# A change to a kernel

A Trainium2 kernel in Tile. Each change is traced through the code before it is run; then its result is given, and at the end why.

## The inputs

The reference program's inputs, by name, type and shape:

~~~text
x: float32 [12500, 128]
src: int32 [212500]
dst: int32 [212500]
edge_weight: float32 [212500]
L0_gnn_W1: float32 [128, 64]
L0_gnn_a_src1: float32 [64]
L0_gnn_a_dst1: float32 [64]
L0_gnn_b1: float32 [64]
L0_gnn_W2: float32 [64, 128]
L0_gnn_a_src2: float32 [128]
L0_gnn_a_dst2: float32 [128]
L0_gnn_b2: float32 [128]
L1_gnn_Wq: float32 [128, 128]
L1_gnn_bq: float32 [128]
L1_gnn_Wk: float32 [128, 128]
L1_gnn_bk: float32 [128]
L1_gnn_Wv: float32 [128, 128]
L1_gnn_bv: float32 [128]
L1_gnn_Wskip: float32 [128, 128]
L1_gnn_bskip: float32 [128]
L1_gnn_Wo: float32 [128, 128]
L1_gnn_bo: float32 [128]
L1_gnn_g1: float32 [128]
L1_gnn_b1: float32 [128]
L1_gnn_Wf1: float32 [128, 512]
L1_gnn_bf1: float32 [512]
L1_gnn_Wf2: float32 [512, 128]
L1_gnn_bf2: float32 [128]
L1_gnn_g2: float32 [128]
L1_gnn_b2: float32 [128]
L2_gnn_Wm: float32 [257, 128]
L2_gnn_bm: float32 [128]
L2_gnn_W1: float32 [256, 128]
L2_gnn_b1: float32 [128]
L2_gnn_W2: float32 [128, 128]
L2_gnn_b2: float32 [128]
~~~

## The kernel

This version passes the check below. Parts that the changes do not touch are left out, as marked.

~~~python
from contextlib import ExitStack
import concourse.bass as bass
import concourse.tile as tile
from concourse import mybir
from concourse.bass import ds
from concourse.masks import make_identity
from concourse._compat import with_exitstack
F32 = mybir.dt.float32
I32 = mybir.dt.int32
BF16 = mybir.dt.bfloat16
F8 = mybir.dt.float8e4
AF = mybir.ActivationFunctionType
ALU = mybir.AluOpType
AX = mybir.AxisListType
SPQ = mybir.EngineType.SP
ACTQ = mybir.EngineType.Activation
N = 12500
E = 212500
P = 128
T = (N + P - 1) // P
NP = T * P
LAST = N - (T - 1) * P
D = 128
HID = 64
H = 8
HD = D // H
FF = 512
CH = (E + P - 1) // P
U = 17
GS = 3
NG = (U + GS - 1) // GS
WB, WF = 3, 3
VW = U + WB + WF
EW = VW * P
RC = (CH + P - 1) // P
CP = RC * P
assert U * T >= CH
K = 16
SP_ = 125
SF = E // SP_
W = 340
# ... lines 42 to 47 stand in the diff
FAR = 255.0
LN_EPS = 1e-5
SM_EPS = 1e-16
@with_exitstack
def gnn_kernel(ctx, tc, a, out):
    nc = tc.nc
    V, S, GP, PE, SY = nc.vector, nc.scalar, nc.gpsimd, nc.tensor, nc.sync
    PSUM = bass.MemoryType.PSUM
    dram = ctx.enter_context(tc.tile_pool(name="dram", bufs=1, space=bass.MemoryType.DRAM))
    const = ctx.enter_context(tc.tile_pool(name="const", bufs=1))
    psp = tc.tile_pool(name="ps", bufs=2, space=PSUM)
    ps_now = psp.__enter__(), {"mm": 2, "b": 2, "t": 2, "h": 2}
    src_e = dram.tile([EP, 1], F32, name="src_e")
    ew_e = dram.tile([EP, 1], F32, name="ew_e")
    dst_e = dram.tile([EP, 1], F32, name="dst_e")
    firsts_d = dram.tile([NB, 1], F32, name="firsts_d")
    list_d = dram.tile([T, 1], I32, name="list_d")
    gen_d = dram.tile([NP, XW], F32, name="gen_d")
    nf_d = dram.tile([5, P], BF16, name="nf_d")
    ww_d = dram.tile([3, D], BF16, name="ww_d")
    feat_d = dram.tile([T, 5, EW], BF16, name="feat_d")
    last_d = dram.tile([T, 5, EW], BF16, name="last_d")
    ewf_d = dram.tile([3, CP * P], BF16, name="ewf_d")
    first_d = dram.tile([1, (CP + 16) * P], BF16, name="first_d")
    xd = dram.tile([NP, D], F32, name="xd")
    x2d = dram.tile([NP, 2 * D], F32, name="x2d")
    st_d = dram.tile([T, P, VW * P], F8, name="st_d")
    se_d = dram.tile([T, P, VW * P], F8, name="se_d")
    t1 = dram.tile([NP, HID + 2], F32, name="t1")
# ... lines 77 to 81 left out
    ident = const.tile([P, P], F32, name="ident")
    make_identity(nc, ident)
    ones = const.tile([P, P], F32, name="ones")
    V.memset(ones, 1.0)
    eps = const.tile([P, 1], F32, name="eps")
    V.memset(eps, LN_EPS)
    jslot_i = const.tile([P, K], I32, name="jslot_i")
    GP.iota(jslot_i, pattern=[[1, K]], base=0, channel_multiplier=0)
    jslot = const.tile([P, K], F32, name="jslot")
    V.tensor_copy(jslot, jslot_i)
    nid_i = const.tile([P, T], I32, name="nid_i")
    GP.iota(nid_i, pattern=[[P, T]], base=0, channel_multiplier=1)
    nid = const.tile([P, T], F32, name="nid")
    V.tensor_copy(nid, nid_i)
    AD = const.tile([P, T], F32, name="AD")
    MX = const.tile([P, T], F32, name="MX")
    RS = const.tile([P, T], F32, name="RS")
    NM = const.tile([P, T], F32, name="NM")
    IDX = const.tile([P, CP], I32, name="IDX")
    FIRST = const.tile([P, CP], BF16, name="FIRST")
    ADX = const.tile([P, T, 3, 2], BF16, name="ADX")
    FLAG = const.tile([P, T], I32, name="FLAG")
    LIST = const.tile([1, T], I32, name="LIST")
    NOV = const.tile([1, 1], I32, name="NOV")
    NCH = const.tile([1, T], I32, name="NCH")
    ROWG = const.tile([P, T], F32, name="ROWG")
    DEGG = const.tile([P, T], F32, name="DEGG")
    def psum(shape, tag, name):
        pool, banks = ps_now
# ... lines 111 to 117 stand in the diff
    def line(ap):
        return ap.rearrange("(o n) -> o n", o=1)
    def col(name):
        return load(name, [P, 1], a[name].rearrange("(p o) -> p o", o=1))
    def row(name):
        n = a[name].shape[0]
        return load(name, [P, n], a[name].partition_broadcast(P))
    w1x = const.tile([P, HID + 2], F32, name="w1x")
    w2x = const.tile([HID, D + 2], F32, name="w2x")
    avs = {}
    for wx, cols, n in ((w1x, HID, "1"), (w2x, D, "2")):
        S.dma_start(wx[:, :cols], a["L0_gnn_W" + n])
        avs[n] = const.tile([cols, 2], F32, name="av" + n)
# ... lines 131 to 213 stand in the diff
            b = pool.tile(shape, BF16, name=f"{name}b{i}")
            S.copy(b, x)
            parts.append(b)
            if i < 2:
                V.tensor_tensor(x, x, b, ALU.subtract)
        return parts
    def square(pool, x, shape, name):
        i = x
        V.tensor_tensor(i, x, x, ALU.mult)
        yield
        hi = pool.tile(shape, BF16, name=name + "hi")
        S.copy(hi, i)
        yield
        lo = pool.tile(shape, BF16, name=name + "lo")
        V.tensor_tensor(lo, i, hi, ALU.subtract)
        yield
        return hi, lo
    blocks = dst_e[0:E, :].rearrange("(b w) o -> b (w o)", w=W)
    def lower(pool, first, target, n, name):
        j1 = pool.tile([n, NB], F32, name=name + "j1")
        nblk = pool.tile([n, 1], F32, name=name + "nb")
        V.tensor_scalar(j1, first[:n, :], target, None, op0=ALU.is_lt, op1=ALU.add,
                        accum_out=nblk)
        blk = pool.tile([n, 1], F32, name=name + "bk")
        V.tensor_scalar(blk, nblk, -1.0, 0.0, op0=ALU.add, op1=ALU.max)
        blk_i = pool.tile([n, 1], I32, name=name + "bi")
        V.tensor_copy(blk_i, blk)
        db = pool.tile([n, W], F32, name=name + "db")
        GP.indirect_dma_start(out=db, out_offset=None, in_=blocks,
                              in_offset=bass.IndirectOffsetOnAxis(ap=blk_i[:, 0:1], axis=0))
        j2 = pool.tile([n, W], F32, name=name + "j2")
        within = pool.tile([n, 1], F32, name=name + "wi")
        V.tensor_scalar(j2, db, target, None, op0=ALU.is_lt, op1=ALU.add, accum_out=within)
        r = pool.tile([n, 1], F32, name=name + "rw")
        V.scalar_tensor_tensor(r, blk, float(W), within, op0=ALU.mult, op1=ALU.add)
        return r
    NF = const.tile([5, P], BF16, name="NF")
    WW = const.tile([9, D], BF16, name="WW")
    B3 = const.tile([3, 5 * D], BF16, name="B3")
    ones3 = const.tile([3, P], BF16, name="ones3")
    V.memset(ones3, 1.0)
    def chunks(out, x, on):
        o = out.rearrange("p (r b) -> p r b", b=RC)
        for b0 in range(0, RC, 4):
            n = min(4, RC - b0)
            px = psum([P, 4, P], "b", "px")
            for b in range(n):
                PE.transpose(px[:, b, :], x[:, (b0 + b) * P:(b0 + b + 1) * P], ident)
            yield
            on(o[:, :, b0:b0 + n].rearrange("p r b -> p b r"), px[:, :n, :])
    def small_rows(rp):
        ni_ = rp.tile([1, P], I32, name="ni_")
        GP.iota(ni_, pattern=[[1, P]], base=0, channel_multiplier=0)
        n_ = rp.tile([1, P], F32, name="n_")
        V.tensor_copy(n_, ni_)
        m2 = rp.tile([1, P], BF16, name="m2")
        V.tensor_scalar_mul(m2, n_, -2.0)
        hi, lo = yield from square(rp, n_, [1, P], "n2")
        o1 = rp.tile([1, P], BF16, name="o1")
        V.memset(o1, 1.0)
# ... lines 274 to 279 stand in the diff
            SY.dma_start(WW[3 * i:3 * i + 3, :],
# ... lines 281 to 325 stand in the diff
        V.tensor_scalar_mul(tn1, tn, -1.0)
        tn2 = wp.tile([P, 1], F32, name="tn2")
# ... lines 328 to 344 stand in the diff
        yield
        flag = wp.tile([1, T], F32, name="flag")
        V.tensor_copy(flag, p2[:1, :T])
        zr = wp.tile([1, T], F32, name="zr")
        V.memset(zr, 0.0)
        ord_ = wp.tile([1, T], F32, name="ord_")
        V.tensor_tensor_scan(ord_, flag, zr, 0.0, op0=ALU.add, op1=ALU.add)
        V.tensor_copy(NOV, ord_[:, T - 1:T])
        at = wp.tile([1, T], F32, name="at")
        V.scalar_tensor_tensor(at, flag, -float(2 * T), ord_, op0=ALU.mult, op1=ALU.add)
        V.tensor_scalar_add(at, at, float(2 * T - 1))
        yield
        pfl = psum([P, P], "mm", "pfl")
        PE.matmul(pfl[:, :T], ones[0:1, :], flag, start=True, stop=True)
        p3 = psum([P, P], "mm", "p3")
        PE.transpose(p3[:T, 0:1], at, ident[0:1, 0:1])
        yield
        V.tensor_copy(FLAG, pfl[:, :T])
        at_i = wp.tile([T, 1], I32, name="at_i")
        V.tensor_copy(at_i, p3[:T, 0:1])
        GP.indirect_dma_start(out=list_d, in_=tid, in_offset=None,
                              out_offset=bass.IndirectOffsetOnAxis(ap=at_i[:, 0:1], axis=0),
                              bounds_check=T - 1, oob_is_err=False)
        SY.dma_start(LIST, list_d.rearrange("(p t) c -> p (t c)", p=1))
        yield
        yield from chunks(IDX, sd, V.tensor_copy)
        ch = wp.tile([P, RC * P], F32, name="ch")
        V.tensor_tensor(ch, dd[:, 1:], dd[:, :RC * P], ALU.not_equal)
        yield
        yield from chunks(FIRST, ch, S.copy)
        m = wp.tile([P, RC * P], BF16, name="m")
        S.mul(m, ch, -BIG)
        SY.dma_start(first_d[0, P:(CP + 1) * P].rearrange("(p f) -> p f", p=P), m)
        yield
        dl = w
        V.tensor_scalar(dl, w, tn1[:T, :], FAR, op0=ALU.add, op1=ALU.min)
        V.tensor_scalar_max(dl, dl, -1.0)
        yield
        xb = wp.tile([T, EW], BF16, name="xb")
        S.copy(xb, dl)
        SY.dma_start(feat_d[:, 2, :], xb)
        hi, lo = yield from square(wp, dl, [T, EW], "q")
# ... lines 387 to 395 stand in the diff
        st = dp.tile([P, GT, V.BN_STATS_DIM], F32, name="st")
        for j in range(GT):
            V.bn_stats(st[:, j, :], x[:, j, :])
        yield
        mv = dp.tile([P, GT, V.BN_AGGR_DIM], F32, name="mv")
        for j in range(GT):
            V.bn_aggr(mv[:, j, :], st[:, j, :])
        yield
        rs = RS[:, at]
# ... lines 405 to 407 left out
        V.scalar_tensor_tensor(NM[:, at], mv[:, :, 0], -1.0, rs, op0=ALU.mult, op1=ALU.mult)
        yield
        pm = psum([P, 512], "h", "pm")[:, :GT * (HID + 2)].rearrange("p (t c) -> p t c", t=GT)
        for j0, n in ((0, 4), (4, GT - 4)):
            h = dp.tile([P, 4, D], F32, name="h")
            for j in range(n):
                t = t0 + j0 + j
# ... lines 415 to 417 left out
            pt = psum([P, 4, P], "t", "pt")
            for j in range(n):
                PE.transpose(pt[:, j, :], h[:, j, :], ident)
            yield
            hT = dp.tile([P, 4, P], F32, name="hT")
            (V.tensor_copy if j0 else S.copy)(hT[:, :n, :], pt[:, :n, :])
            yield
            for j in range(n):
                PE.matmul(pm[:, j0 + j, :], hT[:, j, :], w1x, start=True, stop=True)
            yield
        r = dp.tile([P, GT, HID + 2], F32, name="r")
        V.memset(r[:, :, HID:HID + 1], 1.0)
        S.copy(r[:, :, :HID], pm[:, :, :HID])
        V.tensor_copy(AM[:, at, :], pm[:, :, HID:])
        yield
        V.tensor_copy(r[:, :, HID + 1:], AM[:, at, 0:1])
        SY.dma_start(t1[t0 * P:(t0 + GT) * P, :].rearrange("(t p) c -> p t c", p=P), r)
        yield
    def logits_of_loops(dp):
        V.tensor_copy(AD, AM[:, :, 1])
        e0 = dp.tile([P, T], F32, name="e0")
        V.tensor_add(e0, AM[:, :, 0], AD)
        V.scalar_tensor_tensor(MX, e0, 0.2, e0, op0=ALU.mult, op1=ALU.max)
        am = dp.tile([P, T, 2], F32, name="am")
        V.tensor_copy(am[:, :, 0], AD)
        V.tensor_copy(am[:, :, 1], MX)
        for i in range(3):
# ... lines 445 to 523 stand in the diff
        st = w_([P, V.BN_STATS_DIM], "st")
        V.bn_stats(st, src)
        mv = w_([P, V.BN_AGGR_DIM], "mv")
        V.bn_aggr(mv, st)
        yield
        S.activation(rs, mv[:, 1:2], AF.Sqrt, bias=eps)
        yield
        V.reciprocal(rs, rs)
        V.tensor_scalar(nm, mv[:, 0:1], rs, -1.0, op0=ALU.mult, op1=ALU.mult)
# ... lines 533 to 535 left out
        S.activation(h, x, AF.Relu, bias=NM[:, t:t + 1], scale=RS[:, t:t + 1])
        return h
    def pre(t, x):
        yield from norm(x, RS[:, t:t + 1], NM[:, t:t + 1])
# ... lines 540 to 542 left out
    def features(src, t, c=D):
        x = w_([P, c], "x", 4)
        if src is not a["x"] or t < T - 1:
            SY.dma_start(x, src[rows(t), :])
# ... lines 547 to 550 left out
    def transposed(src, cols=D):
        pt = psum([P, 512], "mm", "pt")
# ... lines 553 to 569 left out
    def gat_begin(t, hT, wx, c, table):
        pm = psum([P, 512], "mm", "pm")
        PE.matmul(pm[:, :c + 2], hT, wx, start=True, stop=True)
        yield
        r = w_([P, D + 2], "gr")
        S.copy(r[:, :c], pm[:, :c])
# ... lines 576 to 586 left out
        V.tensor_copy(ADX[:, t, 0, :], am)
        V.tensor_tensor(rest, am, ADX[:, t, 0, :], ALU.subtract)
        V.tensor_copy(ADX[:, t, 1, :], rest)
        V.tensor_tensor(ADX[:, t, 2, :], rest, ADX[:, t, 1, :], ALU.subtract)
    def gat_end(r, c, bias):
        z = w_([P, 1], "z")
        V.tensor_scalar_add(z, r[:, c:c + 1], SM_EPS)
        V.reciprocal(z, z)
        o = w_([P, D], "go")
        V.scalar_tensor_tensor(o[:, :c], r[:, :c], z, bias, op0=ALU.mult, op1=ALU.add)
        return o[:, :c]
    psp.__exit__(None, None, None)
    def after_gat1(t, r, x):
        o = gat_end(r, HID, b01)
        S.activation(o, o, AF.Relu)
        yield
        oT = yield from transposed(o, HID)
        yield from gat_begin(t, oT, w2x, D, t2)
    def after_gat2(t, r, x):
        o = gat_end(r, D, b02)
        xx = w_([P, 2 * D], "xx")
        V.tensor_add(xx[:, :D], x, o)
        V.tensor_add(xx[:, D:], xx[:, :D], bn2)
        SY.dma_start(x2d[rows(t), :], xx)
        yield
        hT = yield from transposed((yield from pre(t, xx[:, :D])))
        pm = psum([P, 512], "mm", "pm")
        PE.matmul(pm[:, :3 * D], hT, wqkv, start=True, stop=False)
        PE.matmul(pm[:, :3 * D], ones3, B3[:, :3 * D], start=False, stop=True)
        yield
        q3 = work.tile([P, 3 * D], BF16, name="q3_")
        q, rest = pm[:, :D], w_([P, D], "rest")
        S.copy(q3[:, :D], q)
        r = w_([P, D + XW], "kv")
        S.copy(r[:, :D], pm[:, D:2 * D])
        v = r[:, D:].rearrange("p (h d) -> p h d", h=H)
        S.copy(v[:, :, :HD], pm[:, 2 * D:3 * D].rearrange("p (h d) -> p h d", h=H))
        V.memset(v[:, :, HD:], 1.0)
# ... lines 625 to 632 left out
    def after_attn(t, r, x):
# ... lines 634 to 642 left out
        pt = psum([P, 512], "mm", "pt")
# ... lines 644 to 657 left out
        S.activation(y, po, AF.Identity, bias=nm, scale=rs)
        yield
        pt = psum([P, 512], "mm", "pt")
# ... lines 661 to 665 left out
        pf = psum([P, FF // P, P], "mm", "pf")
# ... lines 667 to 674 left out
        PE.matmul(p2, yT, ident, start=True, stop=False)
# ... lines 676 to 682 left out
        S.activation(u, p2, AF.Identity, bias=nm2, scale=rs2)
# ... lines 684 to 740 left out
    def listed(table, c, begin, chunk, wid, ew=False, dt=F32):
        with tc.tile_pool(name="loop", bufs=1) as lp, tc.tile_pool(name="edge", bufs=1) as ed:
# ... lines 743 to 749 left out
            at = lp.tile([P, 1], F32, name="l_at")
# ... lines 751 to 755 left out
            n_over = nc.values_load(NOV[0:1, 0:1], min_val=0, max_val=T)
# ... lines 757 to 794 left out
    def gat_listed(table, c):
        def begin(t, st):
            h, m, s, acc, ad, res = (st[k] for k in ("h", "m", "s", "acc", "ad", "res"))
            SY.dma_start(h[:, :c + 2], table[ds(t * P, P), :])
            V.tensor_copy(ad, AD[:, ds(t, 1)])
            V.tensor_copy(acc[:, :c], h[:, :c])
            V.memset(s[:, 0:1], 1.0)
            V.tensor_copy(m[:, 0:1], MX[:, ds(t, 1)])
            def end():
                V.tensor_copy(res[:, :c], acc[:, :c])
                V.tensor_copy(res[:, c:c + 1], s[:, 0:1])
            return end
        def chunk(g, mk, ng, st):
            m, s, acc, ad, ed = (st["m"][:, 0:1], st["s"][:, 0:1], st["acc"][:, :c], st["ad"],
                                 st["ed"])
            e = ed.tile([P, K], F32, name="e")
            V.tensor_scalar(e, g[:, :, c + 1], ad, None, op0=ALU.add)
            V.scalar_tensor_tensor(e, e, 0.2, e, op0=ALU.mult, op1=ALU.max)
            V.tensor_add(e, e, ng)
            cm = ed.tile([P, 1], F32, name="cm")
            V.reduce_max(cm, e, AX.X)
            nm = ed.tile([P, 1], F32, name="nm")
            V.tensor_scalar(nm, cm, m, -1.0, op0=ALU.max, op1=ALU.mult)
            corr = ed.tile([P, 1], F32, name="corr")
            S.activation(corr, m, AF.Exp, bias=nm)
            ex = ed.tile([P, K], F32, name="ex")
            S.activation(ex, e, AF.Exp, bias=nm)
            V.tensor_scalar_mul(m, nm, -1.0)
            cs = ed.tile([P, 1], F32, name="cs")
            p = ed.tile([P, K], F32, name="p")
            V.scalar_tensor_tensor(p, ex, 1.0, mk, op0=ALU.mult, op1=ALU.mult, accum_out=cs)
            V.scalar_tensor_tensor(s, s, corr, cs, op0=ALU.mult, op1=ALU.add)
            h = g[:, :, :c]
            V.tensor_mul(h, h, p.unsqueeze(2).to_broadcast([P, K, c]))
            red = ed.tile([P, D], F32, name="red")
            V.reduce_sum(red[:, :c], over_slots(h), AX.X)
            V.scalar_tensor_tensor(acc, acc, corr, red[:, :c], op0=ALU.mult, op1=ALU.add)
        listed(table, c + 2, begin, chunk, c + 1)
# ... lines 833 to 877 left out
    def max_chunk(g, mk, ng, st):
        acc, ew, ed = st["acc"][:, :D], st["ew"], st["ed"]
# ... lines 880 to 912 left out
    RG = 4
    RU = RG * NG
    def last_rows(pool):
        tn_i = pool.tile([T, 1], I32, name="tn_i", bufs=1)
# ... lines 917 to 923 left out
        for c0 in range(0, EW, n):
            n = min(n, EW - c0)
            rd_ = pool.tile([T, 4 * P + 1], F32, name="lrd")
# ... lines 927 to 957 left out
        feats, bufs = feat_d, 18
# ... lines 959 to 965 left out
        def load(self, u):
            yield
# ... lines 968 to 1053 left out
    def edge_pass(name, table, wid, dt, wids, work_of, post, extra=()):
        nonlocal ps_now
        w = work_of
        with tc.tile_pool(name=name, bufs=2) as pool, \
                tc.tile_pool(name="ps_" + name, bufs=1, space=PSUM) as pp, tc.manual_schedule():
            ps_now, w.pool, w.table, w.wid, w.dt, w.wids = (pp, w.banks), pool, table, wid, dt, wids
            cal = {}
            def at(r, rank, g):
                cal.setdefault(r, []).append((rank, g))
            for u in range(T):
                r0 = u * RU
                at(r0 - RU, 0, w.load(u))
                at(r0 + RU - 4, 0, w.load2(u))
                for i, _ in enumerate(groups_of(u)):
                    at(r0 - RU + i * RG, 0, w.gather(u, i))
                    at(r0 + i * RG, 5, w.e1(u, i))
                    if w.e2_at is not None:
                        at(r0 + w.e2_at[i], 4, w.e2(u, i))
                if w.chain_at is not None:
                    at(r0 + w.chain_at, 3, w.chain(u))
                n = len(w.batches(u))
                rt = r0 + w.tile_at
                at(rt - RU, 0, w.tile_load(u))
                at(rt, 0, w.x_load(u))
                for b in range(n):
                    at(rt + RU - 9 - 3 * (n - 1 - b), 2, w.batch(u, b, n))
                at(rt + RU - 4, 1, w.ends(u, post))
            for g in extra:
                at(0, 1, g(pool))
            live, r = [], min(cal)
            while live or cal:
                live += cal.pop(r, [])
                live.sort(key=lambda g: g[0])
                live = [g for g in live if next(g[1], live) is not live]
                r += 1
# ... lines 1089 to 1096 left out
    def spread(u, f, sts, c, n, each):
# ... lines 1098 to 1100 left out
        lo = max(c, U - WB)
# ... lines 1102 to 1105 left out
        for i in range(len(todo) + lag):
            if i >= lag:
                t, c0, at, m = todo[i - lag]
# ... lines 1109 to 1111 left out
            if lag and 1 <= i <= len(todo):
                _, _, at, m = todo[i - 1]
# ... lines 1114 to 1143 left out
    def node_max(pool, lg, n0, k, h, pb):
# ... lines 1145 to 1171 left out
        pb = pb[:, :k * r].rearrange("p (s r) -> p s r", s=k)
# ... lines 1173 to 1184 left out
    class gat(Pass):
# ... lines 1186 to 1193 left out
        def load(self, u):
            if self.made:
                self.f[u] = None
                self.st[u] = self.node_hots(u)
            else:
                self.f[u] = nodes_of(self.pool, u)
            yield
# ... lines 1201 to 1230 left out
        def chain(self, u):
# ... lines 1232 to 1237 left out
            pb = yield from node_max(pool, lg, self.n0[u], 1, 1, ps_)
# ... lines 1239 to 1250 left out
            lo = self.lo[u] = pool.tile([P, U, 2], F32, name="lo")
# ... lines 1252 to 1290 left out
    class attn(Pass):
        bufs, source, width = 17, x2d, 2 * D
# ... lines 1293 to 1298 left out
        def load(self, u):
            self.st[u] = self.node_hots(u)
            for t in (u, u + 1):
                if t < T and t not in self.q:
                    self.q[t] = self.pool.tile([P, 3 * D], BF16, name="q", bufs=5)
                    SY.dma_start(self.q[t], tq[rows(t), :])
            yield
# ... lines 1306 to 1326 left out
        def chain(self, u):
# ... lines 1328 to 1332 left out
            pb = yield from node_max(pool, lg, self.n0[u], 3, H, ps_)
# ... lines 1334 to 1353 left out
    class maximum(Pass):
        feats, bufs, source, made = last_d, 20, xd, False
# ... lines 1356 to 1360 left out
        def load(self, u):
            pool = self.pool
            e0, n = u * U * P, chunks_of(u) * P
            w = self.w[u] = pool.tile([9, U * P], BF16, name="w", bufs=3)
            for i in range(3):
                SY.dma_start(w[3 * i:3 * i + 3, :n], ewf_d[:, e0:e0 + n])
            n0 = self.n0[u] = pool.tile([P, U * P], BF16, name="n0", bufs=3)
            SY.dma_start(n0[:, :n], first_d[0, P + e0:P + e0 + n].partition_broadcast(P))
            yield
        def e1(self, u, i):
            pool = self.pool
            c0, m = groups_of(u)[i]
            cols = slice(c0 * P, (c0 + m) * P)
# ... lines 1374 to 1381 left out
            V.tensor_tensor_scan(fm[:, :m, :].rearrange("p j e -> p (j e)"), self.n0[u][:, cols],
                                 pg, self.prev, op0=ALU.add, op1=ALU.max)
            self.prev = fm[:, m - 1, P - 1:P]
            yield
            pt = by4("x", "pt_f")
            for j in range(m):
                PE.transpose(pt[:, j, :], fm[:, j, :], ident)
            yield
            ft = pool.tile([P, GS, D + 1], F32, name="xf", bufs=12)
            V.memset(ft[:, :, D:], 1.0)
            S.copy(ft[:, :m, :D], pt[:, :m, :])
# ... lines 1393 to 1395 left out
        def result(self, t, acc):
            r = yield from self.summed(acc, D + 1)
            self.listed_too(t, r)
            return r
    class total(maximum):
        bufs, made = 24, True
        tile_at = 10
        banks = {"acc": 2, "mm": 2}
        def load(self, u):
            yield
        def e1(self, u, i):
            c0, m = groups_of(u)[i]
# ... lines 1408 to 1415 stand in the diff
    edge_pass("attn", tkv, D + XW, F32, XW, attn(), after_attn)
    with tc.tile_pool(name="wwp", bufs=1) as wp:
        ww = wp.tile([P, D], F32, name="ww")
        SY.dma_start(ww, a["L2_gnn_Wm"][2 * D, :].partition_broadcast(P))
        def with_ww(g, mk, ng, st):
            st["ww"] = ww
            max_chunk(g, mk, ng, st)
        plain_listed(ts_, D, -BIG, True, with_ww)
    edge_pass("max", ts_, D, F32, D + 1, maximum(), after_max)
    plain_listed(th, D + 1, 0.0, False, sum_chunk)
    edge_pass("sum", th, D + 1, F32, D + 1, total(), after_sum)
def sort_edges(tc, a, dram, psum, ident, tri, src_e, ew_e, dst_e):
    nc = tc.nc
    V, S, G, PE, SY = nc.vector, nc.scalar, nc.gpsimd, nc.tensor, nc.sync
    B = SP_
    cnt_d = dram.tile([NP, 1], F32, name="cnt_d")
    start_d = dram.tile([NP, 1], F32, name="start_d")
    rank_d = dram.tile([E, 1], F32, name="rank_d")
    def at(ix):
        return bass.IndirectOffsetOnAxis(ap=ix[:, 0:1], axis=0)
    def col(ap, e, n):
        return ap[ds(e, n)].rearrange("(p o) -> p o", o=1)
    with tc.tile_pool(name="sort", bufs=1) as sp:
        low = sp.tile([B, B], F32, name="low")
        V.memset(low, 1.0)
        G.affine_select(out=low, in_=low, compare_op=ALU.is_gt, fill=0.0, base=0,
                        pattern=[[-1, B]], channel_multiplier=1)
        zero = sp.tile([P, T], F32, name="zero")
# ... lines 1444 to 1473 left out
        run = sp.tile([P, T], F32, name="run")
        V.tensor_tensor_scan(run, cnt, zero, 0.0, op0=ALU.add, op1=ALU.add)
        pt = psum([P, P], "mm", "pt")
# ... lines 1477 to 1482 left out
        V.tensor_tensor_scan(runs, tots, zrow, 0.0, op0=ALU.add, op1=ALU.add)
        V.tensor_sub(runs, runs, tots)
        pb = psum([P, P], "mm", "pb")
        PE.transpose(pb[:, :1], runs, ident[:1, :1])
        base = sp.tile([P, 1], F32, name="base")
        V.tensor_copy(base, pb[:, :1])
        V.tensor_sub(run, run, cnt)
        V.tensor_scalar(run, run, base, None, op0=ALU.add)
# ... lines 1491 to 1536 left out
~~~

## The check

Each version is built for the chip and then run in the instruction-level simulator with its race detector on. The run must end, and the outputs must be finite and agree with the reference within bounds. A version can fail by a data race, a semaphore race, a deadlock, NaN or inf, wrong values, a read of memory that it has not written, or a refusal by the build. The simulator fills memory that was never written with NaN and refuses most reads of bytes that still belong to an earlier tile. Tile gives a tile its slot at its first write; tiles of one tag take their slots in the order in which the code first writes them, while other ready work may be reordered; a deadlock over slots is found when the kernel is built.

## Change 1, to the kernel above

~~~diff
--- before.py
+++ after.py
@@ -42,6 +42,7 @@
 NB = E // W
 EP = max((U * (T - 1) + U + WF) * P + 1, CP * P)
 GT = 7
+XB = 7
 XW = D + H
 HV = HD + 1
 BIG = 1.0e30
@@ -111,7 +112,7 @@
         return pool.tile(shape, F32, tag=tag, name=name, bufs=banks[tag])
     def load(name, shape, src):
         w = const.tile(shape, F32, name="w_" + name)
-        S.dma_start(w, src)
+        SY.dma_start(w, src)
         return w
     def mat(name):
         return load(name, list(a[name].shape), a[name])
@@ -131,83 +132,57 @@
         for i, c in enumerate(("src", "dst")):
             S.dma_start(avs[n][:, i:i + 1],
                         a[f"L0_gnn_a_{c}{n}"].rearrange("(p o) -> p o", o=1))
+    work = ctx.enter_context(tc.tile_pool(name="work", bufs=2))
+    epool = tc.tile_pool(name="edges", bufs=1)
+    ep = epool.__enter__()
+    rd_ = ep.tile([T, EW + 2], F32, name="raw_d")
+    dd = ep.tile([P, RC * P + 1], F32, name="dd")
+    sd = ep.tile([P, RC * P], F32, name="sd")
+    ed_ = ep.tile([P, RC * P], F32, name="ed_")
+    def rows_of(out, src, step, at, n):
+        m = out.shape[1]
+        lo = -(-max(0, -at) // step)
+        hi = (E - at - m) // step + 1
+        if lo > 0:
+            k = -at
+            S.dma_start(out[0:1, k:], src[0:m - k].rearrange("(p f) -> p f", p=1))
+        while lo < min(hi, n):
+            k = min(hi, n) - lo
+            k = k // 16 * 16 or k
+            first = src[at + lo * step:at + lo * step + 1]
+            S.dma_start(out[lo:lo + k, :],
+                        bass.AP(first.tensor, first.offset, [[step, k], [1, m]]))
+            lo += k
+        for p in range(lo, n):
+            k = E - at - p * step
+            if k > 0:
+                S.dma_start(out[p:p + 1, :k],
+                            src[E - k:E].rearrange("(p f) -> p f", p=1))
+    rd_i, dd_i, sd_i = (t.bitcast(I32) for t in (rd_, dd, sd))
+    k = WB * P + 1
+    GP.iota(rd_i[0:1, :k], pattern=[[1, k]], base=-k, channel_multiplier=0)
+    k = E - (U * P * (T - 1) - WB * P - 1)
+    GP.iota(rd_i[96:, k:], pattern=[[1, EW + 2 - k]], base=4 * NP, channel_multiplier=0)
+    GP.memset(dd_i[0:1, 0:1], -1)
+    k = E - (P - 1) * RC * P
+    GP.iota(dd_i[96:, k + 1:], pattern=[[1, RC * P - k]], base=4 * NP, channel_multiplier=0)
+    GP.memset(sd_i[96:, k:], 0)
+    GP.memset(ed_[96:, k:], 0.0)
+    rows_of(dd_i, a["dst"], RC * P, -1, P)
+    rows_of(sd_i, a["src"], RC * P, 0, P)
+    rows_of(rd_i, a["dst"], U * P, -WB * P - 1, T)
+    rows_of(ed_, a["edge_weight"], RC * P, 0, P)
     xpool = tc.tile_pool(name="xin", bufs=1)
     xp = xpool.__enter__()
-    xs_in = []
-    for t0 in range(0, T, GT):
-        x = xp.tile([P, GT, D], F32, name=f"x{t0}")
+    def x_in(t0):
+        x = xp.tile([P, GT, D], F32, name="x_in", bufs=XB)
         n = min(GT, T - 1 - t0)
-        S.dma_start(x[:, :n, :],
-                    a["x"][t0 * P:(t0 + n) * P, :].rearrange("(t p) c -> p t c", p=P))
+        SY.dma_start(x[:, :n, :],
+                     a["x"][t0 * P:(t0 + n) * P, :].rearrange("(t p) c -> p t c", p=P))
         if n < GT:
             V.memset(x[:, n, :], 0.0)
-            S.dma_start(x[:LAST, n, :], a["x"][(T - 1) * P:N, :])
-        xs_in.append(x)
-    wqkv = const.tile([P, 3 * D], F32, name="wqkv")
-    brow = const.tile([1, 5 * D], F32, name="brow")
-    for i, c in enumerate("qkv"):
-        S.dma_start(wqkv[:, i * D:(i + 1) * D], a["L1_gnn_W" + c])
-        S.dma_start(brow[:, i * D:(i + 1) * D], line(a["L1_gnn_b" + c]))
-    b01, b02 = row("L0_gnn_b1"), row("L0_gnn_b2")
-    wskip, wo = mat("L1_gnn_Wskip"), mat("L1_gnn_Wo")
-    wf1 = mat("L1_gnn_Wf1")
-    wf2 = load("wf2", [P, FF // P, D], a["L1_gnn_Wf2"].rearrange("(k p) c -> p k c", p=P))
-    bskip = col("L1_gnn_bskip")
-    bf1 = load("bf1", [P, FF // P], a["L1_gnn_bf1"].rearrange("(k p) -> p k", p=P))
-    bo = load("bo", [1, D], line(a["L1_gnn_bo"]))
-    S.dma_start(brow[:, 4 * D:], line(a["L1_gnn_bf2"]))
-    g1, bn1, g2, bn2 = col("L1_gnn_g1"), col("L1_gnn_b1"), row("L1_gnn_g2"), row("L1_gnn_b2")
-    wres = const.tile([P, D], F32, name="wres")
-    wd = load("wd", [P, D], a["L2_gnn_Wm"][0:D, :])
-    ws = load("ws", [P, D], a["L2_gnn_Wm"][D:2 * D, :])
-    bm = row("L2_gnn_bm")
-    wa = load("wa", [P, D], a["L2_gnn_W1"][0:D, :])
-    wb = load("wb", [P, D], a["L2_gnn_W1"][D:2 * D, :])
-    bh = load("bh", [P, 1], a["L2_gnn_b1"].rearrange("(p o) -> p o", o=1))
-    wu, bu = mat("L2_gnn_W2"), row("L2_gnn_b2")
-    wwr = const.tile([1, D], F32, name="wwr")
-    S.dma_start(wwr, a["L2_gnn_Wm"][2 * D:2 * D + 1, :])
-    with tc.tile_pool(name="edges", bufs=1) as ep:
-        flat = lambda ap: ap.rearrange("(p f) -> p f", p=SP_)
-        dflat = lambda t: t[0:E, :].rearrange("(p f) o -> p (f o)", p=SP_)
-        di = ep.tile([SP_, SF], I32, name="di")
-        ni = ep.tile([SP_, SF], I32, name="ni")
-        si = ep.tile([SP_, SF], I32, name="si")
-        SY.dma_start(di, flat(a["dst"]))
-        SY.dma_start(si, flat(a["src"]))
-        V.memset(ni[:, SF - 1:SF], N)
-        SY.dma_start(ni[0:SP_ - 1, :],
-                     a["dst"][1:1 + (SP_ - 1) * SF].rearrange("(p f) -> p f", f=SF))
-        SY.dma_start(ni[SP_ - 1:SP_, 0:SF - 1],
-                     a["dst"][(SP_ - 1) * SF + 1:E].rearrange("(p f) -> p f", p=1))
-        df = ep.tile([SP_, SF], F32, name="df")
-        sf = ep.tile([SP_, SF], F32, name="sf")
-        V.tensor_copy(df, di)
-        S.copy(sf, si)
-        SY.dma_start(dflat(dst_e), df)
-        SY.dma_start(dflat(src_e), sf)
-        SY.dma_start(dflat(ew_e), flat(a["edge_weight"]))
-        pad = ep.tile([1, EP - E], F32, name="pad")
-        V.memset(pad, 0.0)
-        tail = lambda t: t[E:EP, :].rearrange("(p f) o -> p (f o)", p=1)
-        SY.dma_start(tail(src_e), pad)
-        SY.dma_start(tail(ew_e), pad)
-        pad_i = ep.tile([1, EP - E], I32, name="pad_i")
-        GP.iota(pad_i, pattern=[[1, EP - E]], base=4 * NP, channel_multiplier=0)
-        pad2 = ep.tile([1, EP - E], F32, name="pad2")
-        V.tensor_copy(pad2, pad_i)
-        SY.dma_start(tail(dst_e), pad2)
-        falls = ep.tile([SP_, SF], F32, name="falls")
-        V.tensor_tensor(falls, ni, di, ALU.is_lt)
-        nf = ep.tile([SP_, 1], F32, name="nf")
-        V.tensor_reduce(nf, falls, AX.X, ALU.max)
-        pf = psum([P, P], "mm", "pf")
-        PE.matmul(pf[:1, :1], nf, ones[:SP_, :1], start=True, stop=True)
-        unsorted = ep.tile([1, 1], I32, name="unsorted")
-        V.tensor_copy(unsorted, pf[:1, :1])
-        r_unsorted = nc.values_load(unsorted[0:1, 0:1], min_val=0, max_val=SP_)
-    with tc.If(r_unsorted > 0):
-        sort_edges(tc, a, dram, psum, ident, None, src_e, ew_e, dst_e)
+            SY.dma_start(x[:LAST, n, :], a["x"][(T - 1) * P:N, :])
+        return x
     def three(pool, x, shape, name):
         parts = []
         for i in range(3):
@@ -274,6 +249,23 @@
         for k, x in enumerate((hi, lo, m2, o1, o1)):
             SY.dma_start(nf_d[k:k + 1, :], x)
         SY.dma_start(NF, nf_d)
+    def weight_rows(pool):
+        n = RC * P // 4
+        for i in range(4):
+            cols = slice(i * n, (i + 1) * n)
+            x = pool.tile([P, n], F32, name="ew_x")
+            SY.dma_start(x, flat(ew_e)[:, cols])
+            for j in range(RG):
+                yield
+            for k in range(3):
+                b = pool.tile([P, n], BF16, name="ew_b")
+                S.copy(b, x)
+                SY.dma_start(ewf_d[k].rearrange("(p f) -> p f", p=P)[:, cols], b)
+                yield
+                if k < 2:
+                    V.tensor_tensor(x, x, b, ALU.subtract)
+                    yield
+        rp = pool
         for i, x in enumerate(three(rp, wwr, [1, D], "ww")):
             SY.dma_start(ww_d[i:i + 1, :], x)
         for i in range(3):
@@ -281,45 +273,69 @@
                          ww_d[i:i + 1, :].rearrange("o c -> (o c)").partition_broadcast(3))
         for i, x in enumerate(three(rp, brow, [1, 5 * D], "br")):
             SY.dma_start(B3[i:i + 1, :], x)
-    def prepared(wp):
-        flat = lambda d: d[0:CP * P, :].rearrange("(p f) o -> p (f o)", p=P)
-        rd_ = wp.tile([T, EW + 2], F32, name="raw_d")
-        V.memset(rd_[0:1, :WB * P + 1], -1.0)
-        SY.dma_start(rd_[0:1, WB * P + 1:],
-                     dst_e[0:EW + 1 - WB * P, :].rearrange("(p f) o -> p (f o)", p=1))
-        at1 = dst_e[(U - WB) * P - 1:(U - WB) * P, :]
+        yield
+    flat = lambda d: d[0:CP * P, :].rearrange("(p f) o -> p (f o)", p=P)
+    def in_order(wp):
+        V.tensor_copy(dd, dd_i)
+        yield
+        falls = wp.tile([P, RC * P], BF16, name="falls")
+        nf = wp.tile([P, 1], F32, name="nf")
+        V.scalar_tensor_tensor(falls, dd[:, 1:], 0.0, dd[:, :RC * P], op0=ALU.add, op1=ALU.is_lt,
+                               accum_out=nf)
+        yield
+        V.tensor_copy(sd, sd_i)
+        pf = psum([P, P], "mm", "pf")
+        PE.matmul(pf[:1, :1], nf, ones[:, :1], start=True, stop=True)
+        yield
+        V.tensor_copy(rd_, rd_i)
+        V.tensor_scalar_min(unsorted, pf[:1, :1], 1.0)
+        yield
+        pad_i = wp.tile([1, EP - CP * P], I32, name="pad_i")
+        GP.iota(pad_i, pattern=[[1, EP - CP * P]], base=5 * NP, channel_multiplier=0)
+        pad = wp.tile([1, EP - CP * P], F32, name="pad")
+        V.tensor_copy(pad, pad_i)
+        zero = wp.tile([1, EP - CP * P], F32, name="zero")
+        GP.memset(zero, 0.0)
+        for d, x, y in ((dst_e, dd[:, 1:], pad), (src_e, sd, zero), (ew_e, ed_, zero)):
+            SY.dma_start(flat(d), x)
+            SY.dma_start(d[CP * P:EP, :].rearrange("(p f) o -> p (f o)", p=1), y)
+            yield
+    def from_lists():
+        k = WB * P + 1
+        SY.dma_start(rd_[0:1, k:], dst_e[0:EW + 2 - k, :].rearrange("(p f) o -> p (f o)", p=1))
+        at1 = dst_e[U * P - k:U * P - k + 1, :]
         SY.dma_start(rd_[1:, :], bass.AP(at1.tensor, at1.offset, [[U * P, T - 1], [1, EW + 2]]))
-        sd = wp.tile([P, RC * P], F32, name="sd")
         SY.dma_start(sd, flat(src_e))
-        dd = wp.tile([P, RC * P + 1], F32, name="dd")
-        V.memset(dd[0:1, 0:1], -1.0)
         SY.dma_start(dd[0:1, 1:], dst_e[0:RC * P, :].rearrange("(p f) o -> p (f o)", p=1))
         before = dst_e[RC * P - 1:RC * P, :]
         SY.dma_start(dd[1:, :], bass.AP(before.tensor, before.offset,
                                         [[RC * P, P - 1], [1, RC * P + 1]]))
-        ed_ = wp.tile([P, RC * P], F32, name="ed_")
-        SY.dma_start(ed_, flat(ew_e))
+    def fixed(wp):
         zb = wp.tile([1, 15 * P], BF16, name="zb")
-        V.memset(zb, 0.0)
+        GP.memset(zb, 0.0)
         SY.dma_start(first_d[:, 0:P], zb[:, :P])
         SY.dma_start(first_d[:, (CP + 1) * P:], zb)
-        z = wp.tile([P, 7 * XW], F32, name="zeros")
-        GP.memset(z, 0.0)
-        gz = gen_d.rearrange("(p t) c -> p (t c)", p=P)
-        for k in range(T // 7):
-            SY.dma_start(gz[:, k * 7 * XW:(k + 1) * 7 * XW], z)
-        tn_i = wp.tile([P, 1], I32, name="tn_i")
-        GP.iota(tn_i, pattern=[[0, 1]], base=0, channel_multiplier=P)
-        tid = wp.tile([T, 1], I32, name="tid")
-        GP.iota(tid, pattern=[[0, 1]], base=0, channel_multiplier=1)
         none = wp.tile([1, T], I32, name="none")
         GP.memset(none, 0)
         SY.dma_start(list_d.rearrange("(p t) c -> p (t c)", p=1), none)
         o1 = wp.tile([T, EW], BF16, name="o1")
         GP.memset(o1, 1.0)
+        z = wp.tile([P, 7 * XW], F32, name="zeros")
+        GP.memset(z, 0.0)
+        yield
         for k in (0, 1):
             SY.dma_start(feat_d[:, k, :], o1)
-        yield
+            yield
+        gz = gen_d.rearrange("(p t) c -> p (t c)", p=P)
+        for k in range(T // 7):
+            SY.dma_start(gz[:, k * 7 * XW:(k + 1) * 7 * XW], z)
+            if k % 2:
+                yield
+    def prepared(wp):
+        tn_i = wp.tile([P, 1], I32, name="tn_i")
+        GP.iota(tn_i, pattern=[[0, 1]], base=0, channel_multiplier=P)
+        tid = wp.tile([T, 1], I32, name="tid")
+        GP.iota(tid, pattern=[[0, 1]], base=0, channel_multiplier=1)
         tn = wp.tile([P, 1], F32, name="tn")
         V.tensor_copy(tn, tn_i)
         tn1 = wp.tile([P, 1], F32, name="tn1")
@@ -328,17 +344,16 @@
         V.tensor_scalar_add(tn2, tn, float(P))
         yield
         w = rd_[:, 1:EW + 1]
-        eq = wp.tile([T, EW], BF16, name="eq")
-        V.tensor_tensor(eq[:, P:], w[:, P:], w[:, :EW - P], ALU.is_equal)
-        V.memset(eq[0:1, :(WB + 1) * P], 0.0)
-        yield
+        eq = wp.tile([T, EW - P], BF16, name="eq")
         long_ = wp.tile([T, 1], F32, name="long_")
-        V.tensor_reduce(long_, eq[:, P:], AX.X, ALU.max)
+        V.scalar_tensor_tensor(eq, w[:, P:], 0.0, w[:, :EW - P], op0=ALU.add, op1=ALU.is_equal,
+                               accum_out=long_)
         yield
         f = wp.tile([T, 2], F32, name="f")
         V.tensor_scalar(f[:, 0:1], rd_[:, 0:1], tn[:T, :], long_, op0=ALU.is_ge, op1=ALU.max)
         V.tensor_scalar(f[:, 1:2], rd_[:, EW + 1:], tn2[:T, :], f[:, 0:1], op0=ALU.is_lt,
                         op1=ALU.max)
+        V.tensor_scalar_min(f[:, 1:2], f[:, 1:2], 1.0)
         yield
         p2 = psum([P, P], "mm", "p2")
         PE.transpose(p2[:1, :T], f[:, 1:2], ident[:T, :T])
@@ -387,9 +402,6 @@
         for k, y in ((3, hi), (4, lo)):
             SY.dma_start(feat_d[:, k, :], y)
         yield
-        for i, x in enumerate(three(wp, ed_, [P, RC * P], "ew")):
-            SY.dma_start(ewf_d[i].rearrange("(p f) -> p f", p=P), x)
-            yield
     AM = const.tile([P, T, 2], F32, name="AM")
     def before_gat1(dp, t0, x):
         at = slice(t0, t0 + GT)
@@ -445,79 +457,127 @@
             V.tensor_copy(ADX[:, :, i, :], am)
             if i < 2:
                 V.tensor_tensor(am, am, ADX[:, :, i, :], ALU.subtract)
-    def run(gens, every, also=None, start=0):
+    def run(gens, every, also):
         gens, live, more, turn = iter(gens), [], True, 0
-        while more or live or also is not None:
+        while more or live or also:
             if more and turn % every == 0:
                 g = next(gens, None)
                 more = g is not None
                 if more:
                     live.append(g)
             live = [g for g in live if next(g, live) is not live]
-            if also is not None and turn >= start and next(also, live) is live:
-                also = None
+            also = [g for g in also if next(g, also) is not also]
             turn += 1
-    with tc.manual_schedule(), tc.tile_pool(name="prepared", bufs=1) as wp, \
-            tc.tile_pool(name="before", bufs=3) as dp:
-        late = prepared(wp)
-        next(late)
-        S.mul(wqkv[:, :D], wqkv[:, :D], float(HD) ** -0.5)
-        S.mul(brow[:, :D], brow[:, :D], float(HD) ** -0.5)
-        with tc.tile_pool(name="fold", bufs=1) as fp:
-            for wx, rows_, cols, n in ((w1x, P, HID, "1"), (w2x, HID, D, "2")):
-                pt = psum([P, P], "mm", "pt")
-                PE.transpose(pt[:cols, :rows_], wx[:, :cols], ident[:rows_, :rows_])
-                wt = fp.tile([cols, rows_], F32, name="wt" + n)
-                V.tensor_copy(wt, pt[:cols, :rows_])
-                pv = psum([P, P], "mm", "pv")
-                PE.matmul(pv[:rows_, :2], wt, avs[n], start=True, stop=True)
-                V.tensor_copy(wx[:, cols:cols + 2], pv[:rows_, :2])
+    unsorted = const.tile([1, 1], I32, name="unsorted")
+    some = const.tile([1, 1], I32, name="some")
+    order = tc.manual_schedule()
+    order.__enter__()
+    xs_in = [x_in(t0) for t0 in range(0, XB * GT, GT)]
+    wqkv = const.tile([P, 3 * D], F32, name="wqkv")
+    brow = const.tile([1, 5 * D], F32, name="brow")
+    for i, c in enumerate("qkv"):
+        SY.dma_start(wqkv[:, i * D:(i + 1) * D], a["L1_gnn_W" + c])
+        SY.dma_start(brow[:, i * D:(i + 1) * D], line(a["L1_gnn_b" + c]))
+    b01, b02 = row("L0_gnn_b1"), row("L0_gnn_b2")
+    wskip, wo = mat("L1_gnn_Wskip"), mat("L1_gnn_Wo")
+    wf1 = mat("L1_gnn_Wf1")
+    wf2 = load("wf2", [P, FF // P, D], a["L1_gnn_Wf2"].rearrange("(k p) c -> p k c", p=P))
+    bskip = col("L1_gnn_bskip")
+    bf1 = load("bf1", [P, FF // P], a["L1_gnn_bf1"].rearrange("(k p) -> p k", p=P))
+    bo = load("bo", [1, D], line(a["L1_gnn_bo"]))
+    SY.dma_start(brow[:, 4 * D:], line(a["L1_gnn_bf2"]))
+    g1, bn1, g2, bn2 = col("L1_gnn_g1"), col("L1_gnn_b1"), row("L1_gnn_g2"), row("L1_gnn_b2")
+    wres = const.tile([P, D], F32, name="wres")
+    wd = load("wd", [P, D], a["L2_gnn_Wm"][0:D, :])
+    ws = load("ws", [P, D], a["L2_gnn_Wm"][D:2 * D, :])
+    bm = row("L2_gnn_bm")
+    wa = load("wa", [P, D], a["L2_gnn_W1"][0:D, :])
+    wb = load("wb", [P, D], a["L2_gnn_W1"][D:2 * D, :])
+    bh = load("bh", [P, 1], a["L2_gnn_b1"].rearrange("(p o) -> p o", o=1))
+    wu, bu = mat("L2_gnn_W2"), row("L2_gnn_b2")
+    wwr = const.tile([1, D], F32, name="wwr")
+    SY.dma_start(wwr, a["L2_gnn_Wm"][2 * D:2 * D + 1, :])
+    with tc.tile_pool(name="prepared", bufs=1) as wp, tc.tile_pool(name="before", bufs=3) as dp:
+        def fold(wx, rows_, cols, n):
+            pt = psum([P, P], "mm", "pt")
+            PE.transpose(pt[:cols, :rows_], wx[:, :cols], ident[:rows_, :rows_])
+            yield
+            wt = wp.tile([cols, rows_], F32, name="wt" + n)
+            V.tensor_copy(wt, pt[:cols, :rows_])
+            yield
+            pv = psum([P, P], "mm", "pv")
+            PE.matmul(pv[:rows_, :2], wt, avs[n], start=True, stop=True)
+            yield
+            V.tensor_copy(wx[:, cols:cols + 2], pv[:rows_, :2])
+            yield
+        def folds():
+            for _ in range(40):
+                yield
+            yield from fold(w2x, HID, D, "2")
+            S.mul(wqkv[:, :D], wqkv[:, :D], float(HD) ** -0.5)
+            S.mul(brow[:, :D], brow[:, :D], float(HD) ** -0.5)
             pt = psum([P, P], "mm", "pt")
             PE.transpose(pt, wskip, ident)
-            wt = fp.tile([P, D], F32, name="wst")
+            yield
+            wt = wp.tile([P, D], F32, name="wst")
             V.tensor_copy(wt, pt)
+            yield
             pv = psum([P, P], "mm", "pv")
             PE.matmul(pv, wt, wo, start=True, stop=True)
+            yield
             V.tensor_add(wres, pv, ident)
             pv = psum([P, P], "mm", "pv")
             PE.matmul(pv[:1, :], bskip, wo, start=True, stop=True)
+            yield
             V.tensor_add(brow[:, 3 * D:4 * D], pv[:1, :], bo)
+            yield
+        for _ in fold(w1x, P, HID, "1"):
+            pass
         def others():
-            yield from late
-            yield from small_rows(wp)
-        run((before_gat1(dp, i * GT, x) for i, x in enumerate(xs_in)), 5, others(), 6)
+            for _ in range(4):
+                yield
+            yield from in_order(wp)
+            yield from prepared(wp)
+        def tiles():
+            for i in range(T // GT):
+                if 2 <= i < T // GT - XB + 2:
+                    xs_in.append(x_in((i - 2 + XB) * GT))
+                yield before_gat1(dp, i * GT, xs_in[i])
+        run(tiles(), 5, [others(), fixed(wp), small_rows(wp), folds()])
         logits_of_loops(dp)
+        V.tensor_tensor(some, NOV, unsorted, ALU.add)
     xpool.__exit__(None, None, None)
-    with tc.tile_pool(name="prep", bufs=1) as pp:
-        n_over = nc.values_load(NOV[0:1, 0:1], min_val=0, max_val=T)
-        with tc.For_i(0, n_over) as i:
-            t = nc.values_load(LIST[0:1, ds(i, 1)], min_val=0, max_val=T - 1)
-            db = pp.tile([SP_, SF], F32, name="db")
-            SY.dma_start(db, dst_e[0:E, :].rearrange("(p f) o -> p (f o)", p=SP_))
-            fb = pp.tile([SP_, SF // W], F32, name="fb")
-            V.tensor_copy(fb, db.rearrange("p (b w) -> p b w", w=W)[:, :, 0])
-            SY.dma_start(firsts_d.rearrange("(p b) o -> p (b o)", p=SP_), fb)
-            first = pp.tile([P, NB], F32, name="first")
-            SY.dma_start(first, firsts_d.rearrange("b o -> (b o)").partition_broadcast(P))
-            tg = pp.tile([P, 1], F32, name="tg")
-            V.tensor_copy(tg, nid[:, ds(t, 1)])
-            r0 = lower(pp, first, tg, P, "pa")
-            tg1 = pp.tile([P, 1], F32, name="tg1")
-            V.tensor_scalar_add(tg1, tg, 1.0)
-            r1 = lower(pp, first, tg1, P, "pb")
-            dg = pp.tile([P, 1], F32, name="dg")
-            V.tensor_sub(dg, r1, r0)
-            V.tensor_copy(ROWG[:, ds(t, 1)], r0)
-            V.tensor_copy(DEGG[:, ds(t, 1)], dg)
-            pt = psum([P, P], "mm", "pt")
-            PE.transpose(pt[:1, :], dg, ident)
-            mxd = pp.tile([1, 1], F32, name="mxd")
-            V.reduce_max(mxd, pt[:1, :], AX.X)
-            mxi = pp.tile([1, 1], I32, name="mxi")
-            V.tensor_scalar_add(mxi, mxd, float(K - 1))
-            V.tensor_scalar(NCH[0:1, ds(i, 1)], mxi, K.bit_length() - 1, None,
-                            op0=ALU.arith_shift_right)
-    work = ctx.enter_context(tc.tile_pool(name="work", bufs=2))
+    order.__exit__(None, None, None)
+    def places():
+        with tc.tile_pool(name="prep", bufs=1) as pp:
+            n_over = nc.values_load(NOV[0:1, 0:1], min_val=0, max_val=T)
+            with tc.For_i(0, n_over) as i:
+                t = nc.values_load(LIST[0:1, ds(i, 1)], min_val=0, max_val=T - 1)
+                db = pp.tile([SP_, SF], F32, name="db")
+                SY.dma_start(db, dst_e[0:E, :].rearrange("(p f) o -> p (f o)", p=SP_))
+                fb = pp.tile([SP_, SF // W], F32, name="fb")
+                V.tensor_copy(fb, db.rearrange("p (b w) -> p b w", w=W)[:, :, 0])
+                SY.dma_start(firsts_d.rearrange("(p b) o -> p (b o)", p=SP_), fb)
+                first = pp.tile([P, NB], F32, name="first")
+                SY.dma_start(first, firsts_d.rearrange("b o -> (b o)").partition_broadcast(P))
+                tg = pp.tile([P, 1], F32, name="tg")
+                V.tensor_copy(tg, nid[:, ds(t, 1)])
+                r0 = lower(pp, first, tg, P, "pa")
+                tg1 = pp.tile([P, 1], F32, name="tg1")
+                V.tensor_scalar_add(tg1, tg, 1.0)
+                r1 = lower(pp, first, tg1, P, "pb")
+                dg = pp.tile([P, 1], F32, name="dg")
+                V.tensor_sub(dg, r1, r0)
+                V.tensor_copy(ROWG[:, ds(t, 1)], r0)
+                V.tensor_copy(DEGG[:, ds(t, 1)], dg)
+                pt = psum([P, P], "mm", "pt")
+                PE.transpose(pt[:1, :], dg, ident)
+                mxd = pp.tile([1, 1], F32, name="mxd")
+                V.reduce_max(mxd, pt[:1, :], AX.X)
+                mxi = pp.tile([1, 1], I32, name="mxi")
+                V.tensor_scalar_add(mxi, mxd, float(K - 1))
+                V.tensor_scalar(NCH[0:1, ds(i, 1)], mxi, K.bit_length() - 1, None,
+                                op0=ALU.arith_shift_right)
     def w_(shape, name, bufs=None):
         return work.tile(shape, F32, name=name, bufs=bufs)
     def norm(src, rs, nm):
@@ -1408,8 +1468,22 @@
             for j in range(m):
                 self.rhs[u * U + c0 + j] = self.gs[u, i], j
             yield
-    gat_listed(t1, HID)
-    edge_pass("gat1", t1, HID + 2, F32, HID + 1, gat(HID), after_gat1, [last_rows])
+    some_r = nc.values_load(some[0:1, 0:1], min_val=0, max_val=T + 1)
+    with tc.If(some_r > 0):
+        unsorted_r = nc.values_load(unsorted[0:1, 0:1], min_val=0, max_val=1)
+        with tc.If(unsorted_r > 0):
+            sort_edges(tc, a, dram, psum, ident, None, src_e, ew_e, dst_e)
+            from_lists()
+            with tc.tile_pool(name="again", bufs=1) as wp:
+                none = wp.tile([1, T], I32, name="none_")
+                V.memset(none, 0)
+                SY.dma_start(list_d.rearrange("(p t) c -> p (t c)", p=1), none)
+                for _ in prepared(wp):
+                    pass
+        places()
+        gat_listed(t1, HID)
+    epool.__exit__(None, None, None)
+    edge_pass("gat1", t1, HID + 2, F32, HID + 1, gat(HID), after_gat1, [last_rows, weight_rows])
     gat_listed(t2, D)
     edge_pass("gat2", t2, D + 2, F32, D + 1, gat(D, a["x"]), after_gat2)
     attn_listed()
~~~

### Trace

1. Hunks in order.
   - `XB = 7`.
   - `load` moves to the SY queue.
   - `work`, `edges` and `xin` open early. `rd_`, `dd` and `sd` are filled from the inputs through I32 views, `ed_` directly. `x_in` shares one tag with 7 slots. The old sortedness test and its `tc.If` go.
   - `weight_rows` takes over `ewf_d`, `WW` and `B3`.
   - `in_order`, `from_lists` and `fixed` are new. `prepared` shrinks and sums `long_`.
   - `run` takes a list. Folds become generators. `some` is new. `places` becomes a function.
   - At the end stand a nested `tc.If` with sort, second `prepared`, `places` and `gat_listed`, then `epool.__exit__` and the extra `weight_rows`.

2. Constants. T = 98, CH = 1661, RC = 13, CP*P = 212992, EW = 2944, EP = 1669*128+1 = 213633, RC*P = 1664.

3. `rows_of(rd_i, a["dst"], U * P, -WB * P - 1, T)`: step 2176, at -385, m 2946.
   - lo = 1 and hi = 209939//2176+1 = 97. Row 0 takes columns 385 on.
   - The loop copies rows 1..96 in one DMA (96 is a multiple of 16). Row 97 gets k = 212500+385-211072 = 1813 values.
   - `GP.iota(rd_i[96:, k:]` has the same k = 1813. Row 96 is overwritten afterwards, a WAW that Tile tracks. Every byte is written.

4. `dd`: lo = 1, hi = 127.
   - Rows 1..112, then 113..126. Row 127 gets 1173 columns, and the iota covers 1173..1664, which is 492 columns. Column 0 of row 0 is -1.
   - `sd` and `ed_`: rows 0..111, then 112..126, then 1172 columns of row 127 with the memset behind them. Complete, and engine starts are at partition 0 or 96.

5. `V.tensor_copy(dd, dd_i)` converts in place. Could the two-port mode spoil it? Input and output coincide element for element at 4 bytes, so no element is overwritten before its own read. Values stay far below 2^24.

6. `falls` compares `dd[:, 1:]` with `dd[:, :RC * P]`. The pads rise from 50176, so they add no fall. `nf` is F32, the matmul sums [128,1] against `ones[:, :1]`, and `tensor_scalar_min` makes 0 or 1. `long_` is now a count, but `V.tensor_scalar_min(f[:, 1:2], f[:, 1:2], 1.0)` restores 0/1 before the scan. The removed zeroing of `eq` in row 0 is replaced by distinct values -385..-1.

7. The second `prepared` starts from a used `rd_`: `dl = w` has clamped row 0 columns 1..384 to -1, and `from_lists` writes only from column 385. Then `eq` finds -1 equal to -1 and flags tile 0. That sends one more tile through the listed path; it makes no value wrong, since the clamped feature is -1 either way.

8. Do the x slots run out? `x_in` number 7 is issued at turn 10, ahead of the live generators.
   - Generator 0 reads x last in its second half's `h`. The printed yields before that are after `st`, `mv` and `NM`, then after transpose, copy and matmul of the first half: six.
   - Lines 405 to 407 and 415 to 417 are left out. At most three more yields fit, since step 9 falls in turn 9.
   - i = 8 loads tile 13, the last. The printed lines give no overrun.

9. Does tag `o1` collide in `wp`, one slot? `fixed` writes a [98, 2944] `o1` at turn 0 and reads it at turns 1 and 2. `small_rows` yields three times in `square` (turns 0, 1, 2) and writes its own `o1` at turn 3. `fixed` runs ahead of `small_rows` in each turn and reads at turns 1 and 2, so the first tile's readers come earlier. This closes.

10. PSUM tag `mm`, two slots. `others` starts `in_order` at turn 4, uses `pf` at turns 6 and 7, `p2` at 14 and 15, and `pfl` with `p3` at 16 and 17. `folds` begins after `for _ in range(40)`. Never three at once.

11. `weight_rows`: four pieces of 416 columns of `flat(ew_e)`, written in `in_order` or by the sort before the gat1 pass. `RG` and `flat` are bound before the call. `B3` is first read in `after_gat2` and `WW` later still, so their writes in the gat1 pass precede.

12. PSUM for the moved block. `psum` does `pool, banks = ps_now` and then `pool.tile(...)`. `ps_now` holds `psp.__enter__()`, and the only printed reassignment is inside `edge_pass`.
    - The untouched line `psp.__exit__(None, None, None)` stands after `gat_end`, before `after_gat1`.
    - In the old code sort, `prepared` and the places loop all ran above that line. Now `sort_edges(tc, a, dram, psum, ...)`, `prepared(wp)` and `places()` run at the end, ahead of the first `edge_pass`.
    - So `places` executes `pt = psum([P, P], "mm", "pt")` against a pool that has been left. The sort's `pt` and `pb`, and `p2`, `pfl`, `p3` and `px`, do the same.
    - These calls are traced at build even if `some_r` is 0 at run time. No printed line reopens `psp`.

13. Does anything earlier show such a use to be allowed? In the old order `gat_listed` ran after the exit, but its printed `begin` and `chunk` use only SBUF. Lines 743 to 794 are left out. Nothing printed takes a tile from a left pool, so nothing closes the suspicion. The Trainium skill does not say what an allocator does here.

14. The remaining If parts. `ROWG` and `NCH` stay unwritten when the block is skipped, but then NOV is 0 and the later listed loops make no trip. `epool` exits after its last reader and above `work` in nesting order. `some` is at most 99, within its bound T + 1.

15. Weighing. Row fills, flags, slots and turns close. The one open fault is the PSUM tiles asked of `psp` after its exit: it is met while building, on every schedule and every input. Forecast: the build refuses the kernel at the first `psum` call of the moved block. Some chance of a pass remains, because how the builder treats an exited pool is not shown and all eight banks are idle there.

Verdict before the run: the build refuses it (chance of passing: 36 in 100).

### Result

The version was refused by the build.

~~~text
AssertionError: assertion failed: !self.released
  line 1608, in kernel: gnn_kernel(tc, aps, out)
  line 1475, in gnn_kernel: sort_edges(tc, a, dram, psum, ident, None, src_e, ew_e, dst_e)
  line 1550, in sort_edges: pt = psum([P, P], "mm", "pt")
  line 112, in psum: return pool.tile(shape, F32, tag=tag, name=name, bufs=banks[tag])
~~~

## Trying a fix

Step 12 found this. `!self.released` is the pool behind `psp`: line 1475 calls `sort_edges`, line 1550 asks for `pt`, line 112 calls `pool.tile`. A fresh PSUM pool inside the `tc.If` also serves `prepared` and `places`.

~~~diff
--- before.py
+++ after.py
@@ -1471,15 +1471,17 @@
     some_r = nc.values_load(some[0:1, 0:1], min_val=0, max_val=T + 1)
     with tc.If(some_r > 0):
-        unsorted_r = nc.values_load(unsorted[0:1, 0:1], min_val=0, max_val=1)
-        with tc.If(unsorted_r > 0):
-            sort_edges(tc, a, dram, psum, ident, None, src_e, ew_e, dst_e)
-            from_lists()
-            with tc.tile_pool(name="again", bufs=1) as wp:
-                none = wp.tile([1, T], I32, name="none_")
-                V.memset(none, 0)
-                SY.dma_start(list_d.rearrange("(p t) c -> p (t c)", p=1), none)
-                for _ in prepared(wp):
-                    pass
-        places()
+        with tc.tile_pool(name="ps_again", bufs=2, space=PSUM) as again:
+            ps_now = again, ps_now[1]
+            unsorted_r = nc.values_load(unsorted[0:1, 0:1], min_val=0, max_val=1)
+            with tc.If(unsorted_r > 0):
+                sort_edges(tc, a, dram, psum, ident, None, src_e, ew_e, dst_e)
+                from_lists()
+                with tc.tile_pool(name="again", bufs=1) as wp:
+                    none = wp.tile([1, T], I32, name="none_")
+                    V.memset(none, 0)
+                    SY.dma_start(list_d.rearrange("(p t) c -> p (t c)", p=1), none)
+                    for _ in prepared(wp):
+                        pass
+            places()
         gat_listed(t1, HID)
     epool.__exit__(None, None, None)
~~~

The pool is open for the sort, the second `prepared` and `places`, with the old bank counts 2, 2, 2 and 2. It closes before `gat_listed` and before `edge_pass` sets `ps_now` anew. The remaining risk is what the refusal hid: loops inside the nested `tc.If`, SBUF space beside `edges`, and the later passes with `weight_rows`, none of which has been built yet. A pass is likelier than not. Chance of passing: 68 in 100.

The patched version passed the check.

The passing run confirms that a PSUM pool opened inside the `tc.If` cures the fault for the check, and that nothing else stops the build or the simulated run; the patched version was not run on a chip. The printed result does not show whether the check's input takes either `tc.If` at run time, so the pass shows that the moved block builds, not that it gives right values when it is taken. No part of the change is given up. By the printed code, leaving `psp` open until just before the gat1 `edge_pass` looks like another place to mend.

## Why change 1 failed

The rule comes from the message: a tile may be asked of a pool only while that pool is open in the traced order. It holds for the traced branch, so the run-time value of `some_r` does not matter. Before the change, the sort, `prepared` and the places loop were all traced above the exit of `psp`; that order protected the same lines.

On a chip. The build refuses this version, so no program exists and nothing reaches a chip.

The trace in hindsight. The forecast was right, and for the cause reported. Step 12 decided it. Step 13 left open how a pool that has been left is handled; the message settles that it is refused.

Step 7 is false in the value it gives. After the clamp, `square(wp, dl, [T, EW], "q")` runs with `i = x` and `V.tensor_tensor(i, x, x, ALU.mult)`, so it squares `rd_` in place and leaves 1, not -1, in row 0 columns 1..384. The second `prepared` still flags tile 0, since 1 equals 1, but it writes the feature there as 1, so "the clamped feature is -1 either way" does not hold. Whether that 1 can make a value wrong turns on left-out lines, so the step's "it makes no value wrong" is left without its reason. This has no part in the refusal.

The numbers of steps 2 to 4 recount, among them 212992, 213633, 1813, 1173 and 492. Step 8 touched left-out lines and said so; the patched version keeps those slots and turns as the change wrote them, and it passed.

To carry over. When a block that allocates through a helper is moved later in a kernel, find the pool that the helper holds at the new place and check that its exit is not traced before it.
